# A change to a kernel

A Trainium2 kernel in Tile for eight cores. Each change is traced through the code before it is run; then its result is given, and at the end why.

## The inputs

From the reference program:

~~~python
kernel_name = 'mk_xattn_seq_d2_seqx_r8_20038a'
~~~

The reference program's inputs, by name, type and shape, before any split over the cores:

~~~text
x: bfloat16 [64, 64, 256]
ctx_2048: bfloat16 [64, 64, 256]
L0_xattn_Wg: bfloat16 [32, 64]
L0_xattn_bg: bfloat16 [32]
L0_xattn_Wtheta: bfloat16 [32, 64]
L0_xattn_btheta: bfloat16 [32]
L0_xattn_Wphi: bfloat16 [32, 64]
L0_xattn_bphi: bfloat16 [32]
L0_xattn_Wz: bfloat16 [64, 32]
L0_xattn_bz: bfloat16 [64]
L0_xattn_gamma: bfloat16 [64]
L0_xattn_beta: bfloat16 [64]
L1_xattn_ln1_w: bfloat16 [256]
L1_xattn_ln1_b: bfloat16 [256]
L1_xattn_ln2_w: bfloat16 [256]
L1_xattn_ln2_b: bfloat16 [256]
L1_xattn_maa_x: bfloat16 [256]
L1_xattn_maa_w1: bfloat16 [256, 160]
L1_xattn_maa_w2: bfloat16 [5, 32, 256]
L1_xattn_maa_stack: bfloat16 [5, 256]
L1_xattn_time_decay: bfloat16 [256]
L1_xattn_decay_w1: bfloat16 [256, 64]
L1_xattn_decay_w2: bfloat16 [64, 256]
L1_xattn_faaaa: bfloat16 [32, 8]
L1_xattn_Wr: bfloat16 [256, 256]
L1_xattn_Wk: bfloat16 [256, 256]
L1_xattn_Wv: bfloat16 [256, 256]
L1_xattn_Wg: bfloat16 [256, 256]
L1_xattn_Wo: bfloat16 [256, 256]
L1_xattn_gn_w: bfloat16 [256]
L1_xattn_gn_b: bfloat16 [256]
L1_xattn_ffn_maa_k: bfloat16 [256]
L1_xattn_ffn_maa_r: bfloat16 [256]
L1_xattn_ffn_Wk: bfloat16 [256, 256]
L1_xattn_ffn_Wr: bfloat16 [256, 256]
L1_xattn_ffn_Wv: bfloat16 [256, 256]
~~~

## The kernel

This version passes the check below. Parts that the changes do not touch are left out, as marked.

~~~python
import ml_dtypes
import numpy as np
import concourse.bass as bass
from concourse import mybir
from concourse.kernels.custom_comms.operand import get_peer_info
from concourse.libnrt import PhysicalAddress, logical_to_physical_core_id
ALU = mybir.AluOpType
AF = mybir.ActivationFunctionType
AX = mybir.AxisListType
BF = mybir.dt.bfloat16
F32 = mybir.dt.float32
B, C, CI, E = 8, 64, 32, 256
EPS = 1e-5
GROUPS = [list(range(8))]
def input_shard_spec():
    ranks = ("core_a", "core_b", "hbm")
    return {"x": (ranks, None, None), "ctx_2048": (ranks, None, None)}
def _constants():
    p = np.arange(128)
    ident = np.eye(128)
    blk = (p[:, None] // 8 == p[None, :] // 8).astype(np.float64)
    cols = {}
    parts = []
    at = 0
    def put(name, a):
        nonlocal at
        cols[name] = (at, at + a.shape[1])
        parts.append(a)
        at += a.shape[1]
# ... lines 30 to 40 left out
def kernel(tc, ins, outs):
    nc = tc.nc
    V, S, G, T = nc.vector, nc.scalar, nc.gpsimd, nc.tensor
    mm = T.matmul
    table, cols = _constants()
    ctab = nc.inline_tensor(table, name="ctab")
    L0 = lambda n: ins["L0_xattn_" + n]
    L1 = lambda n: ins["L1_xattn_" + n]
    with tc.sbuf_pool(name="w", bufs=1) as wp:
        qbc = lambda ap: ap.rearrange("p q (b c) -> p q b c", b=B)
        def ps(shape, dtype=F32):
            return pp.tile(shape, dtype, name="mm")
        def sb(name, shape, dtype=BF):
            return wp.tile(shape, dtype, name=name)
# ... lines 55 to 57 left out
        def sb0(name, shape, dtype=BF):
            return w0p.tile(shape, dtype, name=name)
        xa = sb0("xa", [128, 4, E])
        ca = sb0("ca", [128, 4, E])
        wph = sb0("wph", [32, 2, 64])
        wth = sb0("wth", [32, 2, 64])
        wg0 = sb0("wg0", [32, 2, 64])
        bph = sb0("bph", [32, 1])
        wz = sb0("wz", [64, 32])
        con = sb("con", [128, table.shape[1]])
        K = lambda n: con[:, cols[n][0] : cols[n][1]]
        dup = lambda ap: ap.unsqueeze(1).to_broadcast([32, 2, 64])
        nc.sync.dma_start(out=wph[:], in_=dup(L0("Wphi")[:, :]))
        nc.scalar.dma_start(out=wth[:], in_=dup(L0("Wtheta")[:, :]))
        nc.sync.dma_start(out=ca[:], in_=ins["ctx_2048"].rearrange("b c e -> (b c) e").rearrange("(g p) e -> p g e", p=128))
        nc.scalar.dma_start(out=con[:, 0:256], in_=ctab[:, 0:256])
        nc.sync.dma_start(out=xa[:], in_=ins["x"].rearrange("b c e -> (b c) e").rearrange("(g p) e -> p g e", p=128))
        nc.scalar.dma_start(out=bph[:], in_=L0("bphi").rearrange("(a b) -> a b", b=1))
        nc.sync.dma_start(out=wz[:], in_=L0("Wz")[:, :])
        nc.scalar.dma_start(out=wg0[:], in_=dup(L0("Wg")[:, :]))
        wraw = {}
        for i, n in enumerate(("Wv", "Wk", "Wr", "Wg", "Wo", "ffn_Wk", "ffn_Wr", "ffn_Wv")):
            wraw[n] = sb("r_" + n, [128, 2, E])
            nc.sync.dma_start(out=wraw[n][:], in_=L1(n).rearrange("(k p) e -> p k e", p=128))
        amat = sb0("amat", [128, 2, 64])
        gmat = sb0("gmat", [128, 2, 64])
        gz = sb0("gz", [128, 4, 2, 2, 66])
        V.memset(amat[:], 0.0)
        V.memset(gmat[:], 0.0)
        G.memset(gz[:, :, :, :, 64:65], 1.0)
        S.preload_act_table_set("exp_and_others")
# ... lines 89 to 94 left out
        G.dma_start(out=vr[10:11, :], in_=L1("faaaa").rearrange("h s -> (h s)").rearrange("(a e) -> a e", a=1))
        row["stack"] = 11
        G.dma_start(out=vr[11:16, :], in_=L1("maa_stack")[:, :])
# ... lines 98 to 100 left out
        G.dma_start(out=gb[:, 0], in_=L0("gamma").rearrange("(a e) -> a e", a=1).to_broadcast([128, 64]))
        G.dma_start(out=gb[:, 1], in_=L0("beta").rearrange("(a e) -> a e", a=1).to_broadcast([128, 64]))
# ... lines 103 to 132 left out
        dw1 = sb("dw1", [128, 2, 64])
        nc.sync.dma_start(out=dw1[:], in_=L1("decay_w1").rearrange("(h p) o -> p h o", h=2))
        dw2 = sb("dw2", [65, E])
        nc.sync.dma_start(out=dw2[64:65, :], in_=L1("time_decay").rearrange("(a e) -> a e", a=1))
        nc.sync.dma_start(out=dw2[0:64, :], in_=L1("decay_w2")[:, :])
        nc.sync.dma_start(out=con[:, 256:], in_=ctab[:, 256:])
        pp0 = tc.psum_pool(name="ps0", bufs=3)
        pq0 = pp0.__enter__()
        p0 = lambda tag, shape, bufs, dtype=F32: pq0.tile(shape, dtype, name=tag, bufs=bufs)
        idle = sb0("idle", [128, 512])
        V.memset(idle[:], 0.0)
        pwarm = p0("t", [128, 512], 2)
        for i in range(10):
            mm(pwarm[:], lhsT=idle[:, 0:128], rhs=idle[:], start=True, stop=True)
        pa = p0("f", [128, 66], 4)
        mm(pa[:, 0:64], lhsT=wph[:].rearrange("k a b -> k (a b)"), rhs=wth[:, 0], start=True, stop=True)
        mm(pa[:, 64:65], lhsT=wth[:].rearrange("k a b -> k (a b)"), rhs=bph[:], start=True, stop=True)
        for j in range(2):
            V.tensor_copy(amat[64 * j : 64 * j + 64, j], pa[64 * j : 64 * j + 64, 0:64])
        qb = sb("qb", [128, 1], F32)
        V.tensor_copy(qb[:], pa[:, 64:65])
        pz = p0("f", [32, 64], 4, BF)
        T.transpose(pz[:], wz[:], K("ident")[0:64, 0:64])
        wzt = sb0("wzt", [32, 64])
        V.tensor_copy(wzt[:], pz[:])
        pm = p0("f", [128, 64], 4)
        mm(pm[:], lhsT=wg0[:].rearrange("k a b -> k (a b)"), rhs=wzt[:].rearrange("k (c q) -> k q c", q=4), start=True, stop=True)
        for j in range(2):
            V.tensor_copy(gmat[64 * j : 64 * j + 64, j], pm[64 * j : 64 * j + 64, :])
        qts = [sb0(f"qt{i}", [128, 2, E]) for i in range(2)]
        for i in range(2):
            pq = p0("f", [128, 2, E], 4)
            mm(pq[:], lhsT=amat[:].rearrange("k a b -> k (a b)"), rhs=ca[:, 2 * i : 2 * i + 2, :], start=True, stop=True)
            S.activation(qts[i][:], pq[:], AF.Identity, bias=qb[:])
        def mix(n, w, i):
            width = w.shape[2]
            cur, prv = sb(f"mc_{n}", [128, 2, width]), sb(f"mp_{n}", [128, 2, width])
            for h in range(2):
                G.tensor_scalar(cur[:, h, 0:width], w[:, h], der[:, i, h : h + 1], None, ALU.mult)
                G.tensor_scalar(prv[:, h, 0:width], w[:, h], col(n, h), None, ALU.mult)
            mixed[n] = (cur, prv)
        wys = sb("wys", [128, 2, 2, 4, 2, 4, 16])
        pstat = p0("stat", [1, 256], 1)
        pairs = B // 2
        pfs, ets = {}, {}
        def scores(g):
            pf = [p0("f", [128, 2, E], 4) for _ in range(2)]
            for h in range(2):
                for bb in range(2):
                    hp = slice(64 * bb, 64 * bb + 64)
                    mm(pf[bb][:, h], lhsT=qts[g // 2][hp, g % 2, h * 128 : h * 128 + 128], rhs=xa[hp, g, :], start=True, stop=True)
                    pfs[g, bb] = pf[bb]
        def top(g, bb):
            nm = tp.tile([128, 2], F32, name="nm", bufs=4)
            V.tensor_reduce(nm[:], pfs[g, bb][:], AX.X, ALU.max, negate=True)
            return nm
        def expo(g, bb, nm):
            et = tp.tile([128, 2, E], BF, name="et", bufs=4)
            for h in range(2):
                S.activation(et[:, h], pfs[g, bb][:, h], AF.Exp, bias=nm[:, h : h + 1])
            ets[g, bb] = et
        def values(g):
            pg = p0("t", [128, 2, 2, 128], 2)
            for gg in range(2):
                for jh in range(2):
                    mm(pg[:, gg, jh], lhsT=xa[:, g + gg, jh * 128 : jh * 128 + 128],
                       rhs=gmat[:].rearrange("k a b -> k (a b)"), start=True, stop=True)
            S.copy(gz[:, g : g + 2].rearrange("p g j b l -> p (g j) b l")[:, :, :, 0:64],
                   pg[:].rearrange("p g j (b l) -> p (g j) b l", b=2))
        def turned(g, bb):
            pt = p0("t", [128, 2, E], 2, BF)
            for jh in range(2):
                for ih in range(2):
                    T.transpose(pt[:, jh, ih * 128 : ih * 128 + 128], ets[g, bb][:, ih, jh * 128 : jh * 128 + 128], K("ident"))
            return pt
        def stats(g):
            pair = wys[:, g // 2].rearrange("p s q h b c -> p s q h (b c)")[:, :, :, :, 32 * (g % 2) : 32 * (g % 2) + 32]
            for h in range(2):
                mm(pstat[:], lhsT=K("ones")[:, 0:1], rhs=pair[:, :, :, h].rearrange("p s q n -> p (s q) n"),
                   start=g + h == 0, stop=g + h == 4)
        scores(0)
        nms = [top(0, bb) for bb in range(2)]
        values(0)
        for bb in range(2):
            expo(0, bb, nms[bb])
        scores(1)
        mixed = {}
        for g in range(pairs):
# ... lines 221 to 223 left out
            etts = []
            for bb in range(2):
                pt = turned(g, bb)
                if nxt:
                    nm = top(g + 1, bb)
                ett = tp.tile([128, 2, E], BF, name="ett", bufs=3)
                V.tensor_copy(ett[:], pt[:])
                etts.append(ett)
                if nxt:
                    expo(g + 1, bb, nm)
            pw = p0("w", [128, 2, 2, 65], 1)
            for bb in range(2):
                for ih in range(2):
                    for jh in range(2):
                        mm(pw[:, bb, ih, :], lhsT=etts[bb][:, jh, ih * 128 : ih * 128 + 128], rhs=gz[:, g, jh, bb, 0:65],
                           start=jh == 0, stop=jh == 1)
            if g + 2 < pairs:
                scores(g + 2)
            rc = tp.tile([128, 2, 2, 1], F32, name="rc")
            V.reciprocal(rc[:], pw[:, :, :, 64:65])
            for bb in range(2):
                V.tensor_tensor(
                    wys[:, g // 2, 0, :, :, 2 * (g % 2) + bb, :],
                    pw[:, bb, :, 0:64].rearrange("p h (q c) -> p q h c", q=4),
                    rc[:, bb].unsqueeze(1).to_broadcast([128, 4, 2, 16]), ALU.mult,
                )
            pair = wys[:, g // 2].rearrange("p s q h b c -> p s q h (b c)")[:, :, :, :, 32 * (g % 2) : 32 * (g % 2) + 32]
            S.activation(pair[:, 1], pair[:, 0], AF.Square)
            if g:
                stats(g - 1)
            if g == 1:
                vec = sb("vec", [128, 2, 32], F32)
                vst = sb("vst", [128, 2, 2, B])
                for h in range(2):
                    pv = p0("t", [128, 32], 2, BF)
                    T.transpose(pv[:], vr[:, h * 128 : h * 128 + 128], K("ident")[0:32, 0:32])
                    S.copy(vec[:, h], pv[:])
                    S.copy(vst[:, h].rearrange("p j b -> p (j b)"), pv[:, 16:32])
                col = lambda n, h, i=0: vec[:, h, row[n] + i : row[n] + i + 1]
                der = sb("der", [128, 5, 2], F32)
                for i, n in enumerate(("maa_x", "ffn_maa_k", "ffn_maa_r")):
                    G.tensor_scalar(der[:, i], vec[:, :, row[n]], -1.0, 1.0, ALU.mult, ALU.add)
                for i, n in enumerate(("gn_w", "gn_b")):
                    G.tensor_scalar(der[:, 3 + i], vec[:, :, row[n]], 0.5, None, ALU.mult)
# ... lines 268 to 280 left out
        epst = sb("epst", [128, 1], F32)
# ... lines 282 to 287 left out
        spare = sb("spare", [1, 4], F32)
# ... lines 289 to 296 left out
        wt = {}
        def turn(n, eng, scale=None):
            wt[n] = sb("t_" + n, [128, 2, E])
            pw = ps([128, 2, E], BF)
            for h in range(2):
                for k in range(2):
                    T.transpose(pw[:, h, k * 128 : k * 128 + 128], wraw[n][:, k, h * 128 : h * 128 + 128], K("ident"))
            if scale is not None:
                S.activation(wt[n][:], pw[:], AF.Copy, scale=scale)
            else:
                (V.tensor_copy if eng is V else S.copy)(wt[n][:], pw[:])
# ... lines 308 to 314 left out
        pcs = [pp.tile([128, 2, 256], F32, name="patt", bufs=2) for _ in range(2)]
        def centre(g, src, first):
            for h in range(2):
                mm(pcs[g][:, h], lhsT=K("ctr"), rhs=src[:, :, h], start=first and h == 0, stop=False)
                mm(pcs[g][:, h], lhsT=K("nmean"), rhs=src[:, :, 1 - h], start=False, stop=not first and h == 1)
        perm = lambda ap: ap.rearrange("p (c q) -> p q c", q=4)
        gexp = sb("gexp", [128, 4, 8, 16])
        G.tensor_copy(gexp[:], perm(gb[:, 0]).unsqueeze(2).to_broadcast([128, 4, 8, 16]))
        wyg = sb("wyg", [128, 2, 512])
        for n in ("Wv", "Wk"):
            turn(n, V)
        for g in range(2):
            V.tensor_tensor(wyg[:, g], wys[:, g, 0].rearrange("p q h b c -> p (q h b c)"),
                            gexp[:].rearrange("p q a c -> p (q a c)"), ALU.mult)
        for n in ("Wr", "Wg"):
            turn(n, V)
        pst = ps([128, 2, 64])
        mm(pst[:].rearrange("p s l -> p (s l)"), lhsT=onef[:], rhs=every[:], start=True, stop=True)
        pb = ps([128, 3])
        for o in range(3):
            for h in range(2):
                mm(pb[:, o : o + 1], lhsT=w1[:, h, 128 * o : 128 * o + 128], rhs=lnb[:, 1, h : h + 1], start=h == 0, stop=h == 1)
        for g in range(2):
            centre(g, xt[:, g], True)
        thb = sb("thb", [128, 3], F32)
        V.tensor_tensor(thb[:], pb[:], oneb[:].to_broadcast([128, 3]), ALU.add)
        mean, msq, var = (sb(f"bn{i}", [128, 64], F32) for i in range(3))
        v4 = lambda ap: ap.rearrange("p (q c) -> p q c", q=4)
# ... lines 343 to 355 left out
        vdram = nc.dram_tensor("vdram", [2, 128, 512], BF)
        fl = lambda ap: ap.rearrange("p q h n -> p (q h n)")
# ... lines 358 to 361 left out
            w4s.append(w4)
            td = sb(f"td{g}", [65, 4, 64])
            G.memset(td[64:65], 1.0)
            tds.append(td)
        fins = [[sb(f"fin{g}{j}", [128, E]) for j in range(2)] for g in range(2)]
        def late_weights():
            turn("ffn_Wk", S)
            turn("ffn_Wr", S)
            for i, n in ((1, "k"), (2, "r")):
                cur, prv = sb(f"mc_{n}", [128, 2, E]), sb(f"mp_{n}", [128, 2, E])
                w, name = wt["ffn_W" + n], "ffn_maa_" + n
                for h in range(2):
                    S.activation(cur[:, h], w[:, h], AF.Copy, scale=der[:, i, h : h + 1])
                    S.activation(prv[:, h], w[:, h], AF.Copy, scale=col(name, h))
                mixed[name] = (cur, prv)
        def later_weights():
            turn("Wo", S)
            turn("ffn_Wv", S, 0.5)
            pw = ps([128, 2, E])
            for h in range(2):
                for o in range(2):
                    for k in range(2):
                        mm(pw[:, h, o * 128 : o * 128 + 128], lhsT=wraw["Wo"][:, k, h * 128 : h * 128 + 128],
                           rhs=K("ctr" if k == o else "nmean"), start=k == 0, stop=k == 1)
            S.copy(woc[:], pw[:])
            pb = ps([128, 2])
            for h in range(2):
                for k in range(2):
                    mm(pb[:, h : h + 1], lhsT=wt["ffn_Wk"][:, k, h * 128 : h * 128 + 128], rhs=lnb2[:, k : k + 1], start=k == 0, stop=k == 1)
            S.copy(kb[:], pb[:])
        kb = sb("kb", [128, 2], F32)
        woc = sb("woc", [128, 2, E])
        LOOP = ("ad", "sd", "rsd")
        def one(g):
            def t(name, shape, dtype=BF):
                return tp.tile(shape, dtype, name=f"{name}_{g}", bufs=2 if name in LOOP else 1)
            def rstd(parts, w, n):
                pvar = ps([128, n])
                for i, sq in enumerate(parts):
                    mm(pvar[:], lhsT=w, rhs=sq, start=i == 0, stop=i == len(parts) - 1)
                rs = t("rs", [128, n])
                S.activation(rs[:], pvar[:], AF.Abs_reciprocal_sqrt, bias=epst[:])
                return rs
            zs = t("zs", [128, 4, 2, 64])
# ... lines 406 to 438 left out
            for a, b in ((1, 3), (0, 1)):
# ... lines 440 to 446 left out
                for o in range(a, b):
                    S.activation(th[:, o], pth[:, o - a], AF.Tanh, bias=thb[:, o : o + 1])
            def mixed_inputs(which):
                pys = []
                for i, *_ in which:
                    py = ps([128, 4, 2, 64])
                    strip = slice(64 * (i % 2), 64 * (i % 2) + 64)
                    for h in range(2):
                        mm(py[:, :, h], lhsT=w2[strip, i // 2, h * 128 : h * 128 + 128], rhs=th[strip, i // 2], start=True, stop=True)
                    pys.append(py)
                out = []
                for (i, via, eng), py in zip(which, pys):
                    y = t(f"y{i}", [128, 4, 2, 64])
                    if via is S:
                        S.copy(y[:], py[:])
                        V.tensor_tensor(fl(y[:]), fl(y[:]), fl(sx[:]), ALU.mult)
                    else:
                        V.tensor_tensor(fl(y[:]), fl(py[:]), fl(sx[:]), ALU.mult)
                    if eng is None:
                        out.append(y)
                        continue
                    x5 = t(f"x5{i}", [128, 4, 2, 64])
                    eng.tensor_tensor(fl(x5[:]), fl(y[:]), fl(xn[:]), ALU.add)
                    out.append(x5)
                return out
            def project(x5, n):
                po = ps([128, 4, 2, 64])
                for h in range(2):
                    for k in range(2):
                        mm(po[:, :, h], lhsT=wt[n][:, k, h * 128 : h * 128 + 128], rhs=x5[:, :, k], start=k == 0, stop=k == 1)
                return po
            yield
            x5v, yw = mixed_inputs(((2, V, V), (1, V, None)))
            yield
            vt = t("vt", [128, 4, 2, 64])
            S.copy(vt[:], project(x5v, "Wv")[:])
            nc.scalar.dma_start(out=vdram[g], in_=fl(vt[:]))
            vrep = t("vrep", [128, 8, 512])
            src = vdram[g].rearrange("(h d) t -> h d t", d=8)
            for i in range(2):
                nc.sync.dma_start(
                    out=vrep[:, 4 * i : 4 * i + 4],
                    in_=src[:, 4 * i : 4 * i + 4].unsqueeze(1).to_broadcast([16, 8, 4, 512]),
# ... lines 490 to 494 left out
            )
            G.tensor_tensor(z[:].rearrange("p h q n -> p q h n"), zs[:], xt[:, g], ALU.add)
            zf = lambda h: z[:, h].rearrange("p q n -> p (q n)")
            pd = ps([64, 4, 64])
            for i, q in enumerate((3, 0, 2, 1)):
                for x in (xn, yw):
                    for k in range(2):
                        mm(pd[:, i], lhsT=dw1[:, k, :], rhs=x[:, q, k], start=x is xn and k == 0, stop=x is yw and k == 1)
            td = tds[g]
            S.activation(td[0:64].rearrange("p q n -> p (q n)"), pd[:].rearrange("p q n -> p (q n)"), AF.Tanh)
            x5k, x5r = mixed_inputs(((0, V, V), (3, S, G)))
            yield
            pe = ps([128, 4, 2, 64])
            for h in range(2):
                mm(pe[:, :, h], lhsT=dw2[:, h * 128 : h * 128 + 128], rhs=td[:], start=True, stop=True)
            ex = t("ex", [128, 10, 128])
            S.activation(
                ex[:, 2:10].rearrange("p (a b) n -> p a b n", a=2)[:, :, 0:2],
                pe[:].rearrange("p (a b) h n -> p a b (h n)", a=2), AF.Exp,
            )
            kt_ = t("kt", [128, 4, 2, 64])
            S.copy(kt_[:], project(x5k, "Wk")[:])
            V.tensor_tensor(ex[:, 1:5:3], ex[:, 2:4], ex[:, 6:8], ALU.add)
            V.tensor_tensor(ex[:, 8], ex[:, 6], ex[:, 7], ALU.add)
            V.tensor_tensor(ex[:, 0:6:5], ex[:, 2:4], ex[:, 8].unsqueeze(1).to_broadcast([128, 2, 128]), ALU.add)
            e4 = t("e4", [128, 8, 16])
            V.tensor_tensor(e4[:].rearrange("p a c -> p (a c)"), ex[:, 1], ex[:, 4], ALU.add)
            dc = t("dc", [128, 9, 128])
            S.activation(dc[:, 0:3], ex[:, 0:3], AF.Exp, scale=-1.0)
            w4 = w4s[g]
            S.activation(w4[:, :, :, 1:16], e4[:, :, 0:15].unsqueeze(1).to_broadcast([128, 4, 8, 15]), AF.Exp, scale=-1.0)
            S.activation(dc[:, 3:9], ex[:, 3:9], AF.Exp, scale=-1.0)
            q128 = lambda x: x[:].rearrange("p q h n -> p q (h n)")
            kv, vv = q128(kt_), q128(vt)
            kd = t("kd", [128, 4, 128])
            G.tensor_copy(kd[:, 3], kv[:, 3])
            V.tensor_tensor(kd[:, 0:3], kv[:, 0:3], dc[:, 0:3], ALU.mult)
            kdf = kd[:].rearrange("p q n -> p (q n)")
            def outer(i):
                ad = t("ad", [128, 4, 4, 128])
                for j in range(2):
                    V.tensor_tensor(
                        ad[:, 2 * j : 2 * j + 2].rearrange("p d q n -> p d (q n)"), vrep[:, 4 * i + 2 * j : 4 * i + 2 * j + 2],
                        kdf.unsqueeze(1).to_broadcast([128, 2, 512]), ALU.mult,
                    )
                pu = ps([128, 4, 8, 16])
                for q in range(4):
                    mm(pu[:, :, :, 1:16], lhsT=K("ident"),
                       rhs=ad[:, :, q].rearrange("p d (a c) -> p d a c", c=16)[:, :, :, 0:15], start=q == 0, stop=q == 3)
                mm(pu[:, :, :, 0].rearrange("p d (h b) -> p d h b", h=2), lhsT=K("ident"),
                   rhs=s0[:, :, 4 * g : 4 * g + 4, 4 * i : 4 * i + 4].rearrange("p h b d -> p d h b"), start=True, stop=True)
                return pu
            def scan(pu):
                sd = t("sd", [128, 4, 128])
                V.tensor_tensor_scan(
                    sd[:].rearrange("p d n -> p (d n)"), w4[:].rearrange("p d a c -> p (d a c)"),
                    pu[:].rearrange("p d a c -> p (d a c)"), 0.0, ALU.mult, ALU.add,
                )
                return sd
            yield
            rt_ = t("rt", [128, 4, 2, 64])
            S.copy(rt_[:], project(x5r, "Wr")[:])
            rv = q128(rt_)
            yield
            pu0 = outer(0)
            yield
            rd = t("rd", [128, 4, 128])
            G.tensor_copy(rd[:, 0], rv[:, 0])
# ... lines 563 to 566 left out
            G.tensor_tensor(lag[2][:], rv[:, 2:4], kv[:, 0:2], ALU.mult)
            for i in range(2):
                G.tensor_tensor(lag[2][:, i], lag[2][:, i], dc[:, 7 - i], ALU.mult)
            G.tensor_tensor(lag[3][:, 0], rv[:, 3], kv[:, 0], ALU.mult)
            G.tensor_tensor(lag[3][:, 0], lag[3][:, 0], dc[:, 8], ALU.mult)
            sds = [scan(pu0)]
            yield
            pu1 = outer(1)
            (x5g,) = mixed_inputs(((4, S, G),))
            yield
            patt = pp.tile([128, 4, 128], F32, name="patt", bufs=2)
            for l in range(4):
                pl = ps([128, 4 - l, 128])
                if l:
                    mm(pl[:], lhsT=K("blk"), rhs=lag[l][:], start=True, stop=True)
                else:
                    for h in range(2):
                        hs = slice(64 * h, 64 * h + 64)
                        mm(pl[:, :, hs], lhsT=blku[:, h], rhs=lag[0][:, :, hs], start=True, stop=True)
                lv = t(f"lv{l}", [128, 4 - l, 128])
                if l < 2:
                    S.copy(lv[:], pl[:])
                    V.tensor_tensor(lv[:], lv[:], vv[:, 0 : 4 - l], ALU.mult)
                else:
                    V.tensor_tensor(lv[:], pl[:], vv[:, 0 : 4 - l], ALU.mult)
                mm(patt[:, l:4], lhsT=K("c8"), rhs=lv[:], start=l == 0, stop=False)
            sds.append(scan(pu1))
            yield
            po = project(x5g, "Wg")
            tg = t("tg", [128, 4, 2, 64])
            S.activation(tg[:], po[:], AF.Tanh, scale=0.5)
            gs = t("gs", [128, 4, 2, 64])
            V.scalar_tensor_tensor(fl(gs[:]), fl(tg[:]), 1.0, fl(po[:]), ALU.add, ALU.mult)
            gw, gbt = t("y4", [128, 4, 2, 64]), t("gbt", [128, 2, 4, 64])
            for h in range(2):
                S.activation(gw[:, :, h], gs[:, :, h], AF.Copy, scale=der[:, 3, h : h + 1])
                S.activation(gbt[:, h], gs[:, :, h], AF.Copy, scale=der[:, 4, h : h + 1])
            if g == 1:
                S.activation(spare[:, 1:2], tg[0:1, 0, 0, 0:1], AF.Abs_reciprocal_sqrt, bias=epst[0:1])
            for i in range(2):
                sd = sds[i]
                r2 = t("rsd", [128, 2, 4, 128])
                V.tensor_tensor(r2[:], rd[:].unsqueeze(1).to_broadcast([128, 2, 4, 128]),
                                sd[:, 0:2].unsqueeze(2).to_broadcast([128, 2, 4, 128]), ALU.mult)
                rest = []
# ... lines 612 to 615 left out
                for j, rhs in ((0, r2[:, 0]), (1, r2[:, 1]), (3, rest[1][:]), (2, rest[0][:])):
                    mm(patt[:], lhsT=K(f"ce{4 * i + j}"), rhs=rhs, start=False, stop=i == 1 and j == 2)
                if i == 0:
                    yield
            yield
            pa2 = patt[:].rearrange("p q n -> p (q n)")
            sq = t("sq", [128, 2, 256])
            ga, ag = t("y3", [128, 4, 2, 64]), t("ag", [128, 2, 4, 64])
            halves = [slice(256 * i, 256 * i + 256) for i in range(2)]
            for c in halves:
                S.activation(sq[:, c.start // 256], pa2[:, c], AF.Square)
            V.tensor_tensor(fl(ga[:]), pa2, fl(gw[:]), ALU.mult)
            pvs = []
            for c in halves:
                pv = ps([128, 256])
                mm(pv[:], lhsT=K("blkm"), rhs=sq[:, c.start // 256], start=True, stop=True)
                pvs.append(pv)
            flat = lambda x, k: x[:, k].rearrange("p q n -> p (q n)")
            px = ps([128, 2, 256])
            for h in range(2):
                hs = slice(h * 128, h * 128 + 128)
                mm(px[:, h], lhsT=K("ident"), rhs=zc[:, h], start=h == 0, stop=False)
                for k in range(2):
                    mm(px[:, h], lhsT=woc[:, k, hs], rhs=flat(gbt, k), start=False, stop=False)
            yield
            for i in range(2):
                rs = t(f"rg{i}", [128, 256])
                S.activation(rs[:], pvs[i][:], AF.Abs_reciprocal_sqrt, bias=epst[:])
                V.tensor_tensor(
                    ag[:, :, 2 * i : 2 * i + 2].rearrange("p h q n -> p q h n"), ga[:, 2 * i : 2 * i + 2],
                    rs[:].rearrange("p (q h n) -> p q h n", q=2, h=2), ALU.mult,
                )
            yield
            for h in range(2):
                for k in range(2):
                    mm(px[:, h], lhsT=woc[:, k, h * 128 : h * 128 + 128], rhs=flat(ag, k), start=False, stop=h + k == 2)
            sq = t("sq", [128, 2, 256])
            S.activation(sq[:], px[:], AF.Square)
            us = t("un", [128, 2, 256])
            for h in range(2):
                V.tensor_scalar(us[:, h], px[:, h], col("ln2_w", h), None, ALU.mult)
            pv = ps([128, 256])
            for h in range(2):
                mm(pv[:], lhsT=K("mean"), rhs=sq[:, h], start=h == 0, stop=h == 1)
            tok = lambda ap, j: ap[:, 128 * j : 128 * j + 128]
            agf = t("x53", [128, 4, 2, 64])[:].rearrange("p (a b) h n -> p a b h n", a=2).rearrange("p a b h n -> p a (b h n)").rearrange("p a (q n) -> p a q n", q=4)
            G.tensor_tensor(agf, ag[:], gbt[:], ALU.add)
            as_tok = lambda x: x[:].rearrange("p (j b) h n -> p j (b h n)", j=2)
            p2b = as_tok(t("y0", [128, 4, 2, 64]))
            rs = t("rs", [128, 256])
            S.activation(rs[:], pv[:], AF.Abs_reciprocal_sqrt, bias=epst[:])
            if g == 1:
                S.activation(spare[:, 3:4], rs[0:1, 0:1], AF.Tanh)
            p2x = ps([128, 2, E])
            for j in range(2):
                for k in range(2):
                    mm(p2x[:, j, k * 128 : k * 128 + 128], lhsT=tok(zf(k), j), rhs=K("ident"), start=j + k == 0, stop=False)
                for k in range(2):
                    mm(p2x[:, j], lhsT=tok(flat(agf, k), j), rhs=wt["Wo"][:, k, :], start=False, stop=j + k == 2)
            S.copy(p2b, p2x[:])
            yield
            xp2 = t("xp2", [128, 2, 5, 64])
            xf = xp2[:].rearrange("p h q n -> p h (q n)")
            V.tensor_tensor(xf[:, :, 64:320], us[:], rs[:].unsqueeze(1).to_broadcast([128, 2, 256]), ALU.mult)
            b2 = xp2[:].rearrange("p h q (b c) -> p h q b c", b=4)
            V.tensor_copy(b2[:, :, 0, :, 0:1], vst[:, :, 0, 4 * g : 4 * g + 4].unsqueeze(3))
            V.tensor_copy(b2[:, :, 0, :, 1:16], b2[:, :, 4, :, 0:15])
            xb = t("xb", [128, 2, 320])
            G.tensor_tensor(xb[:], xf, lnb2.unsqueeze(2).to_broadcast([128, 2, 320]), ALU.add)
            cur2 = lambda h: xf[:, h, 64:320]
            prv2 = lambda h: xf[:, h, 0:256]
# ... lines 687 to 701 left out
            for j in range(2):
                pr = ps([128, E])
                for k in range(2):
                    mm(pr[:], lhsT=tok(xb[:, k, 64:320], j), rhs=rc_[:, k, :], start=k == 0, stop=False)
                    mm(pr[:], lhsT=tok(xb[:, k, 0:256], j), rhs=rp_[:, k, :], start=False, stop=k == 1)
                S.activation(tr[:, j], pr[:], AF.Tanh, scale=0.5)
            yield
            uu = as_tok(t("y2", [128, 4, 2, 64]))
            for j in range(2):
                pf = ps([128, E])
                for k in range(2):
                    mm(pf[:], lhsT=tok(kk[:, k], j), rhs=wt["ffn_Wv"][:, k, :], start=k == 0, stop=k == 1)
                V.scalar_tensor_tensor(uu[:, j], tr[:, j], 1.0, pf[:], ALU.add, ALU.mult)
                V.tensor_tensor(fins[g][j][:], uu[:, j], p2b[:, j], ALU.add)
        runs = [one(0), one(1)]
        for at in range(17):
            for run in runs:
                next(run)
            if at == 6:
                late_weights()
            if at == 9:
                later_weights()
        for g in (0, 0, 1, 0, 1, 1):
            next(runs[g], None)
        pieces = [(g, j) for g in range(2) for j in range(2)]
        allf = [tp.tile([128, 8, E], BF, name=f"allf{g}{j}") for g, j in pieces]
        orow = outs[0].rearrange("b l e -> (b l) e").rearrange("(r g n t q) e -> g q t n r e", r=8, g=2, t=2, q=2)
        with tc.collective(replica_groups=GROUPS, shared_outs=[a[:] for a in allf], sems=4) as cc:
            for arm in tc.SwitchCoreId([mybir.EngineType.Pool, mybir.EngineType.SP], n=128):
# ... lines 731 to 748 left out
~~~

## The check

Each version is built for the chip and then run in the instruction-level simulator with its race detector on. The run must end, and the outputs must be finite and agree with the reference within bounds. A version can fail by a data race, a semaphore race, a deadlock, NaN or inf, wrong values, a read of memory that it has not written, or a refusal by the build. The simulator fills memory that was never written with NaN and refuses most reads of bytes that still belong to an earlier tile. Tile gives a tile its slot at its first write; tiles of one tag take their slots in the order in which the code first writes them, while other ready work may be reordered; a deadlock over slots is found when the kernel is built. The race detector takes semaphore waits and drains, with what follows from them, as order. Queue order serves between TensorE's matmuls and transposes, except in the row-tile case below; on another engine it does not order a compute instruction's write after an earlier compute instruction's read, whatever the distance. It also counts as data races, when nothing orders them, two engines on one PSUM bank and 32-partition quadrant, reads included; two matmuls from different row tiles of one tiling mode into one bank and quadrant; and two Pool instructions in which different Q7 cores both read or both write the same 16 partitions, the cores being counted from each operand's start partition. A wait on an engine's compute instruction covers its earlier compute instructions. Most reads of SBUF or PSUM bytes last written under another tensor's name are refused, padding included.

## Change 1, to the kernel above

~~~diff
--- before.py
+++ after.py
@@ -69,12 +69,15 @@
         dup = lambda ap: ap.unsqueeze(1).to_broadcast([32, 2, 64])
         nc.sync.dma_start(out=wph[:], in_=dup(L0("Wphi")[:, :]))
         nc.scalar.dma_start(out=wth[:], in_=dup(L0("Wtheta")[:, :]))
-        nc.sync.dma_start(out=ca[:], in_=ins["ctx_2048"].rearrange("b c e -> (b c) e").rearrange("(g p) e -> p g e", p=128))
-        nc.scalar.dma_start(out=con[:, 0:256], in_=ctab[:, 0:256])
-        nc.sync.dma_start(out=xa[:], in_=ins["x"].rearrange("b c e -> (b c) e").rearrange("(g p) e -> p g e", p=128))
-        nc.scalar.dma_start(out=bph[:], in_=L0("bphi").rearrange("(a b) -> a b", b=1))
-        nc.sync.dma_start(out=wz[:], in_=L0("Wz")[:, :])
-        nc.scalar.dma_start(out=wg0[:], in_=dup(L0("Wg")[:, :]))
+        halves = lambda n: ins[n].rearrange("b c e -> (b c) e").rearrange("(g p) e -> p g e", p=128)
+        nc.sync.dma_start(out=ca[:, 0:2], in_=halves("ctx_2048")[:, 0:2])
+        nc.scalar.dma_start(out=xa[:, 0:2], in_=halves("x")[:, 0:2])
+        nc.sync.dma_start(out=con[:, 0:256], in_=ctab[:, 0:256])
+        nc.scalar.dma_start(out=ca[:, 2:4], in_=halves("ctx_2048")[:, 2:4])
+        nc.sync.dma_start(out=xa[:, 2:4], in_=halves("x")[:, 2:4])
+        G.dma_start(out=bph[:], in_=L0("bphi").rearrange("(a b) -> a b", b=1))
+        G.dma_start(out=wg0[:], in_=dup(L0("Wg")[:, :]))
+        G.dma_start(out=wz[:], in_=L0("Wz")[:, :])
         wraw = {}
         for i, n in enumerate(("Wv", "Wk", "Wr", "Wg", "Wo", "ffn_Wk", "ffn_Wr", "ffn_Wv")):
             wraw[n] = sb("r_" + n, [128, 2, E])
@@ -142,23 +145,18 @@
         idle = sb0("idle", [128, 512])
         V.memset(idle[:], 0.0)
         pwarm = p0("t", [128, 512], 2)
-        for i in range(10):
-            mm(pwarm[:], lhsT=idle[:, 0:128], rhs=idle[:], start=True, stop=True)
+        def warm(n):
+            for i in range(n):
+                mm(pwarm[:], lhsT=idle[:, 0:128], rhs=idle[:], start=True, stop=True)
+        warm(5)
         pa = p0("f", [128, 66], 4)
         mm(pa[:, 0:64], lhsT=wph[:].rearrange("k a b -> k (a b)"), rhs=wth[:, 0], start=True, stop=True)
         mm(pa[:, 64:65], lhsT=wth[:].rearrange("k a b -> k (a b)"), rhs=bph[:], start=True, stop=True)
+        warm(2)
         for j in range(2):
             V.tensor_copy(amat[64 * j : 64 * j + 64, j], pa[64 * j : 64 * j + 64, 0:64])
         qb = sb("qb", [128, 1], F32)
         V.tensor_copy(qb[:], pa[:, 64:65])
-        pz = p0("f", [32, 64], 4, BF)
-        T.transpose(pz[:], wz[:], K("ident")[0:64, 0:64])
-        wzt = sb0("wzt", [32, 64])
-        V.tensor_copy(wzt[:], pz[:])
-        pm = p0("f", [128, 64], 4)
-        mm(pm[:], lhsT=wg0[:].rearrange("k a b -> k (a b)"), rhs=wzt[:].rearrange("k (c q) -> k q c", q=4), start=True, stop=True)
-        for j in range(2):
-            V.tensor_copy(gmat[64 * j : 64 * j + 64, j], pm[64 * j : 64 * j + 64, :])
         qts = [sb0(f"qt{i}", [128, 2, E]) for i in range(2)]
         for i in range(2):
             pq = p0("f", [128, 2, E], 4)
@@ -211,6 +209,14 @@
                 mm(pstat[:], lhsT=K("ones")[:, 0:1], rhs=pair[:, :, :, h].rearrange("p s q n -> p (s q) n"),
                    start=g + h == 0, stop=g + h == 4)
         scores(0)
+        pz = p0("t", [32, 64], 2, BF)
+        T.transpose(pz[:], wz[:], K("ident")[0:64, 0:64])
+        wzt = sb0("wzt", [32, 64])
+        V.tensor_copy(wzt[:], pz[:])
+        pm = p0("t", [128, 64], 2)
+        mm(pm[:], lhsT=wg0[:].rearrange("k a b -> k (a b)"), rhs=wzt[:].rearrange("k (c q) -> k q c", q=4), start=True, stop=True)
+        for j in range(2):
+            V.tensor_copy(gmat[64 * j : 64 * j + 64, j], pm[64 * j : 64 * j + 64, :])
         nms = [top(0, bb) for bb in range(2)]
         values(0)
         for bb in range(2):
@@ -227,7 +233,10 @@
                 if nxt:
                     nm = top(g + 1, bb)
                 ett = tp.tile([128, 2, E], BF, name="ett", bufs=3)
-                V.tensor_copy(ett[:], pt[:])
+                if bb and g % 2 == 0:
+                    S.copy(ett[:], pt[:])
+                else:
+                    V.tensor_copy(ett[:], pt[:])
                 etts.append(ett)
                 if nxt:
                     expo(g + 1, bb, nm)
@@ -251,6 +260,7 @@
             S.activation(pair[:, 1], pair[:, 0], AF.Square)
             if g:
                 stats(g - 1)
+                mm(pstat[:], lhsT=idle[:, 0:1], rhs=idle[:, 0:256], start=False, stop=False)
             if g == 1:
                 vec = sb("vec", [128, 2, 32], F32)
                 vst = sb("vst", [128, 2, 2, B])
@@ -326,7 +336,7 @@
         for g in range(2):
             V.tensor_tensor(wyg[:, g], wys[:, g, 0].rearrange("p q h b c -> p (q h b c)"),
                             gexp[:].rearrange("p q a c -> p (q a c)"), ALU.mult)
-        for n in ("Wr", "Wg"):
+        for n in ("Wr", "Wg", "ffn_Wk", "ffn_Wr"):
             turn(n, V)
         pst = ps([128, 2, 64])
         mm(pst[:].rearrange("p s l -> p (s l)"), lhsT=onef[:], rhs=every[:], start=True, stop=True)
@@ -365,8 +375,6 @@
             tds.append(td)
         fins = [[sb(f"fin{g}{j}", [128, E]) for j in range(2)] for g in range(2)]
         def late_weights():
-            turn("ffn_Wk", S)
-            turn("ffn_Wr", S)
             for i, n in ((1, "k"), (2, "r")):
                 cur, prv = sb(f"mc_{n}", [128, 2, E]), sb(f"mp_{n}", [128, 2, E])
                 w, name = wt["ffn_W" + n], "ffn_maa_" + n
@@ -375,22 +383,29 @@
                     S.activation(prv[:, h], w[:, h], AF.Copy, scale=col(name, h))
                 mixed[name] = (cur, prv)
         def later_weights():
-            turn("Wo", S)
-            turn("ffn_Wv", S, 0.5)
+            pt = ps([128, 2, E], BF)
             pw = ps([128, 2, E])
+            for h in range(2):
+                for k in range(2):
+                    T.transpose(pt[:, h, k * 128 : k * 128 + 128], wraw["Wo"][:, k, h * 128 : h * 128 + 128], K("ident"))
             for h in range(2):
                 for o in range(2):
                     for k in range(2):
                         mm(pw[:, h, o * 128 : o * 128 + 128], lhsT=wraw["Wo"][:, k, h * 128 : h * 128 + 128],
                            rhs=K("ctr" if k == o else "nmean"), start=k == 0, stop=k == 1)
-            S.copy(woc[:], pw[:])
+            for i in range(2):
+                for h in range(2):
+                    S.activation(woc[:, i, h], pw[:, h], AF.Copy, scale=der[:, 3 + i, h : h + 1])
+                    S.activation(wow[:, i, h], pt[:, h], AF.Copy, scale=der[:, 3 + i, h : h + 1])
+            turn("ffn_Wv", S, 0.5)
             pb = ps([128, 2])
             for h in range(2):
                 for k in range(2):
                     mm(pb[:, h : h + 1], lhsT=wt["ffn_Wk"][:, k, h * 128 : h * 128 + 128], rhs=lnb2[:, k : k + 1], start=k == 0, stop=k == 1)
             S.copy(kb[:], pb[:])
         kb = sb("kb", [128, 2], F32)
-        woc = sb("woc", [128, 2, E])
+        woc = sb("woc", [128, 2, 2, E])
+        wow = sb("wow", [128, 2, 2, E])
         LOOP = ("ad", "sd", "rsd")
         def one(g):
             def t(name, shape, dtype=BF):
@@ -469,17 +484,19 @@
                     eng.tensor_tensor(fl(x5[:]), fl(y[:]), fl(xn[:]), ALU.add)
                     out.append(x5)
                 return out
-            def project(x5, n):
+            def project(n, *parts):
                 po = ps([128, 4, 2, 64])
                 for h in range(2):
-                    for k in range(2):
-                        mm(po[:, :, h], lhsT=wt[n][:, k, h * 128 : h * 128 + 128], rhs=x5[:, :, k], start=k == 0, stop=k == 1)
+                    for x in parts:
+                        for k in range(2):
+                            mm(po[:, :, h], lhsT=wt[n][:, k, h * 128 : h * 128 + 128], rhs=x[:, :, k],
+                               start=x is parts[0] and k == 0, stop=x is parts[-1] and k == 1)
                 return po
             yield
             x5v, yw = mixed_inputs(((2, V, V), (1, V, None)))
             yield
             vt = t("vt", [128, 4, 2, 64])
-            S.copy(vt[:], project(x5v, "Wv")[:])
+            S.copy(vt[:], project("Wv", x5v)[:])
             nc.scalar.dma_start(out=vdram[g], in_=fl(vt[:]))
             vrep = t("vrep", [128, 8, 512])
             src = vdram[g].rearrange("(h d) t -> h d t", d=8)
@@ -502,7 +519,7 @@
                         mm(pd[:, i], lhsT=dw1[:, k, :], rhs=x[:, q, k], start=x is xn and k == 0, stop=x is yw and k == 1)
             td = tds[g]
             S.activation(td[0:64].rearrange("p q n -> p (q n)"), pd[:].rearrange("p q n -> p (q n)"), AF.Tanh)
-            x5k, x5r = mixed_inputs(((0, V, V), (3, S, G)))
+            x5k, x5r = mixed_inputs(((0, V, V), (3, S, None)))
             yield
             pe = ps([128, 4, 2, 64])
             for h in range(2):
@@ -513,7 +530,7 @@
                 pe[:].rearrange("p (a b) h n -> p a b (h n)", a=2), AF.Exp,
             )
             kt_ = t("kt", [128, 4, 2, 64])
-            S.copy(kt_[:], project(x5k, "Wk")[:])
+            S.copy(kt_[:], project("Wk", x5k)[:])
             V.tensor_tensor(ex[:, 1:5:3], ex[:, 2:4], ex[:, 6:8], ALU.add)
             V.tensor_tensor(ex[:, 8], ex[:, 6], ex[:, 7], ALU.add)
             V.tensor_tensor(ex[:, 0:6:5], ex[:, 2:4], ex[:, 8].unsqueeze(1).to_broadcast([128, 2, 128]), ALU.add)
@@ -533,7 +550,7 @@
             def outer(i):
                 ad = t("ad", [128, 4, 4, 128])
                 for j in range(2):
-                    V.tensor_tensor(
+                    (G if i and j else V).tensor_tensor(
                         ad[:, 2 * j : 2 * j + 2].rearrange("p d q n -> p d (q n)"), vrep[:, 4 * i + 2 * j : 4 * i + 2 * j + 2],
                         kdf.unsqueeze(1).to_broadcast([128, 2, 512]), ALU.mult,
                     )
@@ -553,7 +570,7 @@
                 return sd
             yield
             rt_ = t("rt", [128, 4, 2, 64])
-            S.copy(rt_[:], project(x5r, "Wr")[:])
+            S.copy(rt_[:], project("Wr", xn, x5r)[:])
             rv = q128(rt_)
             yield
             pu0 = outer(0)
@@ -570,9 +587,17 @@
             G.tensor_tensor(lag[3][:, 0], rv[:, 3], kv[:, 0], ALU.mult)
             G.tensor_tensor(lag[3][:, 0], lag[3][:, 0], dc[:, 8], ALU.mult)
             sds = [scan(pu0)]
-            yield
+            (x5g,) = mixed_inputs(((4, S, None),))
+            yield
+            po = project("Wg", xn, x5g)
+            tg = t("tg", [128, 4, 2, 64])
+            S.activation(tg[:], po[:], AF.Tanh, scale=0.5)
+            gs = t("gs", [128, 2, 4, 64])
+            gsq = gs[:].rearrange("p h q n -> p q h n")
+            V.scalar_tensor_tensor(gsq, tg[:], 1.0, po[:], ALU.add, ALU.mult)
+            if g == 1:
+                S.activation(spare[:, 1:2], tg[0:1, 0, 0, 0:1], AF.Abs_reciprocal_sqrt, bias=epst[0:1])
             pu1 = outer(1)
-            (x5g,) = mixed_inputs(((4, S, G),))
             yield
             patt = pp.tile([128, 4, 128], F32, name="patt", bufs=2)
             for l in range(4):
@@ -592,17 +617,6 @@
                 mm(patt[:, l:4], lhsT=K("c8"), rhs=lv[:], start=l == 0, stop=False)
             sds.append(scan(pu1))
             yield
-            po = project(x5g, "Wg")
-            tg = t("tg", [128, 4, 2, 64])
-            S.activation(tg[:], po[:], AF.Tanh, scale=0.5)
-            gs = t("gs", [128, 4, 2, 64])
-            V.scalar_tensor_tensor(fl(gs[:]), fl(tg[:]), 1.0, fl(po[:]), ALU.add, ALU.mult)
-            gw, gbt = t("y4", [128, 4, 2, 64]), t("gbt", [128, 2, 4, 64])
-            for h in range(2):
-                S.activation(gw[:, :, h], gs[:, :, h], AF.Copy, scale=der[:, 3, h : h + 1])
-                S.activation(gbt[:, h], gs[:, :, h], AF.Copy, scale=der[:, 4, h : h + 1])
-            if g == 1:
-                S.activation(spare[:, 1:2], tg[0:1, 0, 0, 0:1], AF.Abs_reciprocal_sqrt, bias=epst[0:1])
             for i in range(2):
                 sd = sds[i]
                 r2 = t("rsd", [128, 2, 4, 128])
@@ -624,7 +638,7 @@
             halves = [slice(256 * i, 256 * i + 256) for i in range(2)]
             for c in halves:
                 S.activation(sq[:, c.start // 256], pa2[:, c], AF.Square)
-            V.tensor_tensor(fl(ga[:]), pa2, fl(gw[:]), ALU.mult)
+            V.tensor_tensor(ga[:], patt[:].rearrange("p q (h n) -> p q h n", h=2), gsq, ALU.mult)
             pvs = []
             for c in halves:
                 pv = ps([128, 256])
@@ -636,7 +650,7 @@
                 hs = slice(h * 128, h * 128 + 128)
                 mm(px[:, h], lhsT=K("ident"), rhs=zc[:, h], start=h == 0, stop=False)
                 for k in range(2):
-                    mm(px[:, h], lhsT=woc[:, k, hs], rhs=flat(gbt, k), start=False, stop=False)
+                    mm(px[:, h], lhsT=woc[:, 1, k, hs], rhs=flat(gs, k), start=False, stop=False)
             yield
             for i in range(2):
                 rs = t(f"rg{i}", [128, 256])
@@ -648,7 +662,7 @@
             yield
             for h in range(2):
                 for k in range(2):
-                    mm(px[:, h], lhsT=woc[:, k, h * 128 : h * 128 + 128], rhs=flat(ag, k), start=False, stop=h + k == 2)
+                    mm(px[:, h], lhsT=woc[:, 0, k, h * 128 : h * 128 + 128], rhs=flat(ag, k), start=False, stop=h + k == 2)
             sq = t("sq", [128, 2, 256])
             S.activation(sq[:], px[:], AF.Square)
             us = t("un", [128, 2, 256])
@@ -658,8 +672,6 @@
             for h in range(2):
                 mm(pv[:], lhsT=K("mean"), rhs=sq[:, h], start=h == 0, stop=h == 1)
             tok = lambda ap, j: ap[:, 128 * j : 128 * j + 128]
-            agf = t("x53", [128, 4, 2, 64])[:].rearrange("p (a b) h n -> p a b h n", a=2).rearrange("p a b h n -> p a (b h n)").rearrange("p a (q n) -> p a q n", q=4)
-            G.tensor_tensor(agf, ag[:], gbt[:], ALU.add)
             as_tok = lambda x: x[:].rearrange("p (j b) h n -> p j (b h n)", j=2)
             p2b = as_tok(t("y0", [128, 4, 2, 64]))
             rs = t("rs", [128, 256])
@@ -670,8 +682,9 @@
             for j in range(2):
                 for k in range(2):
                     mm(p2x[:, j, k * 128 : k * 128 + 128], lhsT=tok(zf(k), j), rhs=K("ident"), start=j + k == 0, stop=False)
-                for k in range(2):
-                    mm(p2x[:, j], lhsT=tok(flat(agf, k), j), rhs=wt["Wo"][:, k, :], start=False, stop=j + k == 2)
+                for i, x in ((1, gs), (0, ag)):
+                    for k in range(2):
+                        mm(p2x[:, j], lhsT=tok(flat(x, k), j), rhs=wow[:, i, k, :], start=False, stop=i == 0 and j + k == 2)
             S.copy(p2b, p2x[:])
             yield
             xp2 = t("xp2", [128, 2, 5, 64])
@@ -714,14 +727,14 @@
                 V.scalar_tensor_tensor(uu[:, j], tr[:, j], 1.0, pf[:], ALU.add, ALU.mult)
                 V.tensor_tensor(fins[g][j][:], uu[:, j], p2b[:, j], ALU.add)
         runs = [one(0), one(1)]
-        for at in range(17):
+        for at in range(11):
             for run in runs:
                 next(run)
             if at == 6:
                 late_weights()
-            if at == 9:
+            if at == 8:
                 later_weights()
-        for g in (0, 0, 1, 0, 1, 1):
+        for g in (0, 0, 1, 0, 1, 0, 0, 1, 0, 1, 1, 0, 1, 0, 1, 0, 1, 1):
             next(runs[g], None)
         pieces = [(g, j) for g in range(2) for j in range(2)]
         allf = [tp.tile([128, 8, E], BF, name=f"allf{g}{j}") for g, j in pieces]
~~~

### Trace

1. The diff, hunk by hunk.
 - Loads: `ca` and `xa` arrive in halves on sync and scalar. `con[:, 0:256]` moves to sync. `bph`, `wg0` and `wz` move to the Pool queue.
 - Warm-up: `warm(5)` and `warm(2)` on `pwarm`, tag "t".
 - `pz` and `pm` move from tag "f" to tag "t", after `scores(0)`.
 - `ett` for bb=1 and even g is copied by ScalarE.
 - A zero matmul is added into `pstat`.
 - `ffn_Wk` and `ffn_Wr` are turned early, by VectorE.
 - `later_weights`: `woc` and `wow` become [128,2,2,E], scaled by `der`, and `wt["Wo"]` disappears.
 - `project` takes several parts. `x5r` and `x5g` are no longer summed with `xn`.
 - Half of `ad` in `outer(1)` goes to Pool.
 - The Wg stage moves earlier, and `gs` becomes [128,2,4,64].
 - `gw`, `gbt` and `agf` go.
 - The generator drive changes to 11 common rounds plus 18 single ones.

2. Loads. `halves("x")[:, 0:2]` and `[:, 2:4]` cover g = 0..3 once, and `ca` is the same. `scores(0)` reads `xa[hp, 0, :]` and `qts[0]`; `values(0)` reads `xa[:, 0]` and `xa[:, 1]`. Each byte is written under its own name first, and Tile makes the waits. The Pool loads are plain copies, with a source broadcast for `wg0`, which a source may have. The local `halves` list inside `one` is assigned there before use and does not touch the lambda.

3. PSUM in the first phase. Tags are t 2, f 4, stat 1, w 1, which makes 8 banks. Does moving `pz` and `pm` jam tag "t"? First writes run `pwarm`, `pz`, `pm`, `pg`, then `pt`. `pwarm` ends with `warm(2)`, before `pz` in TensorE order. `pm` takes one of two slots, and `pg` waits at most for the copy out of `pz`, which needs only `wz` and `con`. In "f" the order is `pa`, `pq`, `pq`, two `pf`, two `pf`. The fifth tile waits for the copies of `pa`, which depend on nothing later. No cycle forms.

4. `gmat` is cleared by VectorE, then filled by two block copies from `pm`, and `values(0)` reads it afterwards in the text. Same values as before.

5. ScalarE copy of `ett`. At g=0, bb=1, ScalarE holds the copy of `pt`, then `expo(1, 1)`. The transposes feeding `pt` need `ets[0,1]`, issued earlier on ScalarE. At g=2 the same holds, with `ets[2,1]` made in trip g=1. A bf16 read of PSUM is legal for ScalarE.

6. The zero matmul. `stats(0)` has start at h=0. The addition comes at g = 1, 2, 3, each after `stats(g - 1)`. The stop falls at g+h == 4, which is `stats(3)`, h=1; its call is on a line left out. Does the addition alter sums? `idle` is entirely zero, the output is [1,256], and `start=False` adds zero to bits set by the group. It stays in the open group.

7. Early turns. `turn("ffn_Wk", V)` writes `t_ffn_Wk` from `wraw`, and `late_weights` at round 6 reads it later. Each turn takes one "mm" bank and frees it with one copy.

8. `later_weights` timing. It runs after nine rounds. The printed yields before the first use of `woc` number eleven: before `x5v`, after it, after `x5k`, before `rt_`, before `outer(0)`, after it, before the Wg stage, before `patt`, after `scan(pu1)`, inside i == 0, after the i loop. So `woc` is read in the twelfth segment or later. Unprinted yields only push it later. The old drive gave 17+3 calls per generator. The new one gives 11+9, counting nine zeros and nine ones. Yields removed and added are equal, so the last segment is still reached.

9. Slots in "mm" (its bufs value is left out). In the old order both generators reached the `px` stage together, holding two `px` and four `pv`. Is the new order worse? Taking `px` as the 16th call: generator 0 makes its set, frees both `pvs` in the 17th, and then generator 1 makes its own. That leaves two `px` and two `pvs`; generator 0's 18th call adds `pv` and `p2x`, for six at most. The old peak was six as well. If unprinted yields shift this by one, stages of the i loop, which make no "mm" tile, fall in between. `pu1` is created after `po` has been read and lives to the next segment, as before. `later_weights` takes `pt` and `pw` together; it now comes a round sooner, and on this count before `pu0` exists rather than beside two of them.

10. Algebra of the group norm gate. Before: `ga = patt*gs*der3`, `gbt = gs*der4`. Now `woc[:, 0, k]` carries `der[:, 3, k]` per row, and a row is the contracted channel of half k, so the factor sits on the same partition. `woc[:, 1, k]` with `gs` replaces `woc` with `gbt`. In `p2x`, `wow[:, 1]` with `gs` and `wow[:, 0]` with `ag` replace `agf`. `pt[:, h]` has the layout of the old `wt["Wo"][:, h]`. Only bf16 rounding moves.

11. Accumulation flags. `p2x` starts only at j=k=0 and stops at i=0, j=1, k=1, the last matmul. `px` starts at h=0 and stops at h=k=1. `project("Wr", xn, x5r)` starts on `xn`, k=0 and stops on the last part, k=1, for each h. The second h's start clears bits only, after the first group has closed, so its data stays.

12. Reuse of names. `x5r` is now the tile `y3_g`, read by Wr's project before `ga` is first written under "y3". `x5g` is `y4_g`, read by Wg's project; the second use of "y4" is gone. `x53` was the home of `agf`, now gone. `gs_g` stays live until `p2x`, with bufs=1 and one allocation per generator.

13. Layout of `gs`. `gsq` views p h q n as p q h n, shape [128,4,2,64], matching `tg[:]` and `po[:]`. `flat(gs, k)` then gives q n order, as `ag` does. Is the operand legal? The output has three free dims (steps 64, 256, 1), which cannot merge, in a `scalar_tensor_tensor` whose earlier uses were flat. `tensor_tensor` has three 3-D patterns and no immediates by the Trainium skill's "DVE: scalar operands" page. For `scalar_tensor_tensor`, which carries an immediate as well, the Trainium skill does not state a pattern limit. The suspicion stays open as a risk, with no printed line making it a failure. One PSUM input only, `po`, is within the rule.

14. `ga`: `patt` viewed [128,4,2,64] times `gsq`, on `tensor_tensor` with one PSUM input and 3-D patterns. Legal.

15. Pool's half of `ad` (i=1, j=1). It reads `vrep` and `kdf`, both in SBUF, and writes `ad[:, 2:4]`, disjoint from VectorE's half. All operands start at partition 0, so each Q7 core keeps to its own partitions. The matmuls wait for both writers.

16. Space. `woc` grows 1,024 bytes and `wow` adds 2,048. `t_Wo` frees 1,024, and `gbt`, `x53` and `x54` free 1,024 each per generator. Use falls unless unseen lines keep one of those names.

17. Weighing. Nothing certain fails. The riskiest new read is `woc[:, 1, k, hs]`, closed by `if at == 8: later_weights()` against a twelfth-or-later segment. The open risk is the three-dim output of `scalar_tensor_tensor`, which would appear as a build refusal. The forecast is that the version passes.

Verdict before the run: it passes the check (chance of passing: 69 in 100).

### Result

The version was refused by the build.

~~~text
AssertionError: scalar_tensor_tensor: out lowers to [[512, 128], [64, 4], [256, 2], [1, 64]], which has 3 free dimensions of more than one element; the compiler back end takes at most two besides the partition dimension (contiguous dimensions merge: slice or rearrange the operand so that they do, or issue one scalar_tensor_tensor per outer index) (the compiler back end: "ScalarTensorTensor instruction requires 2D or 3D inputs")
~~~

## Trying a fix

Step 13 left this open. The message's out steps, [64, 4], [256, 2], [1, 64], are `gsq`, the q, h, n view of `gs`, which `scalar_tensor_tensor` may not write. One instruction per `h` writes contiguous `gs[:, h]` and keeps the layout that `flat(gs, k)` needs.

~~~diff
--- before.py
+++ after.py
@@ -595,5 +595,6 @@
             gs = t("gs", [128, 2, 4, 64])
             gsq = gs[:].rearrange("p h q n -> p q h n")
-            V.scalar_tensor_tensor(gsq, tg[:], 1.0, po[:], ALU.add, ALU.mult)
+            for h in range(2):
+                V.scalar_tensor_tensor(gs[:, h], tg[:, :, h], 1.0, po[:, :, h], ALU.add, ALU.mult)
             if g == 1:
                 S.activation(spare[:, 1:2], tg[0:1, 0, 0, 0:1], AF.Abs_reciprocal_sqrt, bias=epst[0:1])
~~~

For each `h` the output merges to one free dimension of 256, and `tg[:, :, h]` and `po[:, :, h]` have two, within the limit. The two writes cover `gs` once, with the same values, and add no tile. `gsq` stays as an input of `tensor_tensor`, which already takes three free dimensions for `wys` and `ag`. What remains is a fault that the refusal hid, such as a slot deadlock in "mm" under the new order of rounds. Chance of passing: 82 in 100.

The patched version passed the check.

The pass confirms that this was the fault and that no second one lay behind it for the check; the patched version was not run on a chip. The patch cures the fault for the check. It gives up the single instruction for one per `h`, adds no order beyond that and keeps the change's layout of `gs`. The other printed call of this instruction, on `uu[:, j]`, is flat and needs no mending.

## Why change 1 failed

The rule comes from the message: `scalar_tensor_tensor` takes at most two free dimensions of more than one element, after contiguous ones merge. Merging q with h in `gsq` would need a q step of 512, and merging h with n an h step of 64. Before the change, `fl(...)` flattened all three operands to one dimension. `gsq` remains legal as an input of `V.tensor_tensor`, as the passing build shows.

On a chip. The build refuses this version, so no program exists and nothing reaches a chip.

The trace in hindsight. Step 13 reached the right line and the right steps, said that they cannot merge, and then left it: "The suspicion stays open as a risk, with no printed line making it a failure." Step 17 turned that into "Nothing certain fails." A limit that the trace had not settled was treated as leave to pass.

The number two comes from the message. The Trainium skill's scalar-operand page does set the layout of three 3-D patterns apart as one with no immediates, and this instruction carries `1.0`. The printed code also pointed at the place: before the change the call flattened every operand, and the other printed call, on `uu[:, j]`, `tr[:, j]` and `pf[:]`, has one free dimension. The edit was thus the first printed one to give this instruction a permuted output.

The drive counts (17+3 and 11+9), the eleven yields and the eight banks recount correctly. The slot argument of step 9 rests on an assumed call number. The patched version's build found no deadlock over slots, which bears out its conclusion but not that number.

To carry over. When a layout change puts a permuted view into `scalar_tensor_tensor`, lower each operand to its steps and counts, merge what is contiguous, and require at most two free dimensions. A view that `tensor_tensor` accepts is no evidence for it.
